# A change to a kernel

A Trainium2 kernel in raw Bass. Each change is traced through the code before it is run; then its result is given, and at the end why.

## The inputs

From the reference program:

~~~python
kernel_name = 'mk_seq_postln_d2_jaxref_r8_69c835'
~~~

The reference program's inputs, by name, type and shape:

~~~text
L0_attn_x: float32 [8, 256, 256]
L0_attn_W_Q: float32 [16, 128, 256]
L0_attn_W_K: float32 [16, 128, 256]
L0_attn_W_V: float32 [16, 128, 256]
L0_attn_W_O: float32 [16, 256, 128]
L0_ffn_gate_w: float32 [256, 32]
L0_ffn_wg: float32 [32, 256, 96]
L0_ffn_wu: float32 [32, 256, 96]
L0_ffn_wd: float32 [32, 96, 256]
L0_ffn_sg: float32 [256, 192]
L0_ffn_su: float32 [256, 192]
L0_ffn_sd: float32 [192, 256]
L1_attn_in_proj_w: float32 [1160, 256]
L1_attn_conv_w: float32 [640, 4]
L1_attn_conv_b: float32 [640]
L1_attn_dt_bias: float32 [8]
L1_attn_A_log: float32 [8]
L1_attn_D: float32 [8]
L1_attn_norm_w: float32 [512]
L1_attn_out_proj_w: float32 [256, 512]
L1_ffn_gate_w: float32 [16, 256]
L1_ffn_expert_up_w: float32 [16, 352, 256]
L1_ffn_expert_down_w: float32 [16, 256, 176]
L1_ffn_shared_up_w: float32 [704, 256]
L1_ffn_shared_down_w: float32 [256, 352]
~~~

## The kernel

This version passes the check below. Parts that the changes do not touch are left out, as marked.

~~~python
from contextlib import ExitStack
import concourse.bass as bass
from concourse import mybir
F32 = mybir.dt.float32
F32R = mybir.dt.float32r
I32 = mybir.dt.int32
ALU = mybir.AluOpType
ACT = mybir.ActivationFunctionType
AX = mybir.AxisListType
P = 128
BATCH, SEQ, D = 8, 256, 256
T = BATCH * SEQ
TILES = T // P
DC = D // P
BANK = 512
LN_EPS = 1e-5
QUAD = 4
QUADS = TILES // QUAD
HEADS, DH = 16, 128
HG = 2
GROUPS = HEADS // HG
PAIRS = BATCH // 2
UNITS = PAIRS * HG * 2
JOBS = 2 * HG + 2
WQ, WK, WV, WO = 0, HG * DC * DH, 2 * HG * DC * DH, 3 * HG * DC * DH
WA = 3 * HG * DC * DH + HG * D
MASKED = -1e9 * DH ** 0.5
SCALE = DH ** -0.5
SEL = 40
OUT = -1e30
SENTINEL = -2e30
TAKEN = -3e30
HALF = P // 2
SLOT = 32
HALVES = 2
HALF_TILES = TILES // HALVES
HALF_T = T // HALVES
BLOCK = 128
BLOCK_BITS = 7
REGION = HALF_T
REGION_BITS = 10
L0 = dict(layer=0, experts=32, width=96, top=6, up=2 * 96)
L1 = dict(layer=1, experts=16, width=176, top=4, groups=4, top_groups=2, up=3 * P)
LAYERS = L0, L1
SHARED = 2
def most_blocks(f):
    return (HALF_T * f["top"] + f["experts"] * (BLOCK - 1)) // BLOCK
# ... lines 48 to 53 left out
ZERO_ROWS = 1792
ZEROED = 6
XS_ROWS = ZERO_ROWS * ZEROED * (GROUPS - 1) // HALVES
assert max(f["last_row"] for f in LAYERS) + BLOCK <= XS_ROWS
E, NH, HP, NS, TAPS = 512, 8, 64, 64, 4
EJ = E // P
CJ = EJ + 1
PT = 2 * SEQ
SSM_EPS = 1e-6
ROW = 3 * P
IN_JOBS = 10
def shared_blocks(f, tiles):
    return [(f, None, t, s) for t in tiles for s in range(SHARED)]
def routed_blocks(f, h):
    return [(f, h, m, None) for m in range(f["blocks"])]
STREAM = shared_blocks(L0, range(TILES))
FIRST = {}
for _f, _h in ((L0, 0), (L0, 1), (L1, 0), (L1, 1)):
    if (_f, _h) == (L1, 0):
        FIRST["shared", 0] = len(STREAM)
        STREAM += shared_blocks(L1, range(HALF_TILES))
    FIRST[_f["layer"], _h] = len(STREAM)
    STREAM += routed_blocks(_f, _h)
FIRST["shared", 1] = len(STREAM)
STREAM += shared_blocks(L1, range(HALF_TILES, TILES))
BLOCKS = len(STREAM)
LAST = {(f["layer"], h): n for n, (f, h, _, _) in enumerate(STREAM)}
SHARED_AT = {(f["layer"], t): n for n, (f, h, t, s) in enumerate(STREAM) if h is None and s == 0}
def is_routed(n):
    return STREAM[n][1] is not None
def gives_output(n):
    return is_routed(n) or STREAM[n][3] == SHARED - 1
ROUTED = [n for n in range(BLOCKS) if is_routed(n)]
ROUTED_OF = {n: r for r, n in enumerate(ROUTED)}
OUTPUTS = [0]
for _n in range(BLOCKS):
    OUTPUTS.append(OUTPUTS[-1] + gives_output(_n))
L0_ROUTED = HALVES * L0["blocks"]
XB_RING, OUT_RING = 4, 4
L1_RING = 4
L0_RING = 2 * L1_RING
def out_place(n):
    f, h, m, _ = STREAM[n]
    before = sum(-(-STREAM[FIRST[k]][0]["blocks"] // 2) for k in ((0, 0), (0, 1), (1, 0), (1, 1)) if FIRST[k] < FIRST[f["layer"], h])
    return before + m // 2, m % 2
def ring_of(r):
    if r < L0_ROUTED:
        return r % L0_RING, r // L0_RING
    r -= L0_ROUTED
    k = r % L1_RING
    return k, len(range(k, L0_ROUTED, L0_RING)) + r // L1_RING
def gathered(f, t):
    return sum(LAYERS[i]["top"] for i in range(2) for u in range(TILES)
               if (i, u) <= (f["layer"], t) and (i * TILES + u) % 2 == (f["layer"] * TILES + t) % 2)
FRONT = 18, 50
SLOTS = 102
SPAN = (FIRST[0, 1], FIRST["shared", 0]), (FIRST["shared", 0], FIRST[1, 1] - 8)
def slots_at(n):
    for h, (a, b) in enumerate(SPAN):
        if a <= n < b:
            for v in range((n - a) * SLOTS // (b - a), (n - a + 1) * SLOTS // (b - a)):
                yield h, v
GATHERED = 0, 3, 6, 9, 18, 21, 27, 31
COMBINED = (4, 5), (7, 8), (10, 11), (13, 14), (25, 26), (28, 29), (32, 34), (37, 38)
TAIL = FIRST[1, 1]
def tail_mix(j):
    return TAIL + 8 + 5 * j if j < HALF_TILES else FIRST["shared", 1] + (5, 8, 10, 12)[j - HALF_TILES]
def load_at(n):
    f, h, m, _ = STREAM[n]
    first = FIRST[f["layer"], h]
    if f is L0:
        weights = first - 5 if h == 0 and m < L0_RING - 1 else n - 6
    else:
        weights = first - 5 if h == 0 and m < L1_RING else n - 3
    return weights, max(n - 6, first - 4 + m // 2)
LOADS = {}
for _n in ROUTED:
    for _kind, _at in zip(("weights", "rows"), load_at(_n)):
        LOADS.setdefault(_at, []).append((_kind, _n))
def weigh_at(f, q):
    return FIRST[0, 0] + 4 + 4 * q if f is L0 else TAIL + (1, 4, 10, 15)[q]
TURNED = {12: [(0, 0)], 13: [(0, 1)], 14: [(1, 0)], 15: [(1, 1)], 18: [(2, 0)], 19: [(2, 1)]}
def program(nc, x_rows, x_cols, attn_w, l0_gate, l1_gate, l0_w, l1_w, l0_shared, l1_shared, in_w_rows, ssm_cols, out_w, out):
    with ExitStack() as ctx:
        def sem(name):
            return ctx.enter_context(nc.semaphore(name))
        def dram(name, shape):
            return nc.dram_tensor(name, shape, F32, kind="Internal").ap()
        def hold(eng, semaphore, count):
            if not isinstance(count, int) or count > 0:
                eng.wait_ge(semaphore, count)
                eng.sem_inc(held, 1)
        held = sem("held")
        def wait(eng, semaphore, count):
            if not isinstance(count, int) or count > 0:
                eng.wait_ge(semaphore, count)
        class Region:
            def __init__(self, at):
                self.at = at
            def __call__(self, name, shape, dt=F32):
                size = 4
                for n in shape[1:]:
                    size *= n
                t = nc.alloc_sbuf_tensor_at(name, shape, dt, offset=self.at)
                self.at += -(-size // 64) * 64
                assert self.at <= nc.sbuf_usable_end, (name, self.at)
                return t
# ... lines 161 to 171 left out
        psum = ctx.enter_context(nc.psum_tensor("psum", [P, 8, BANK], F32))
# ... lines 173 to 200 left out
        S_BANK, PT_BANK, Z_BANK, O_BANK, QKV_BANK = 0, 2, 3, 4, 6
        def passes(a_hi, a_lo, b_hi, b_lo):
            return ((a_hi, b_hi), (a_hi, b_lo), (a_lo, b_hi))
        def attn_schedule(next_group):
            lag_t, lag_v, lag_o = 2, 3, 4
            for i in range(UNITS + lag_o):
                jobs = []
                bp = i // (2 * HG)
                if i < UNITS - 2 * HG:
                    jobs = [(bp + 1, j) for j in ((0, 1), (2,), (3, 4), (5,))[i % 4]]
                elif UNITS - 3 <= i < UNITS - 3 + JOBS and next_group:
                    jobs = [(PAIRS, i - (UNITS - 3))]
                yield i, jobs[:1], jobs[1:], i if i < UNITS else None, *(i - g if 0 <= i - g < UNITS else None for g in (lag_t, lag_v, lag_o))
        def token_tile(bank, i):
            return bank.rearrange("p (b i t) -> p b i t", b=2, i=2)[:, :, i, :]
        def unit(u):
            return u // (2 * HG), u % (2 * HG) // 2, u % 2
# ... lines 218 to 225 left out
        ones, before = res("ones", [P, P]), res("before", [P, P])
# ... lines 227 to 249 left out
        def by_expert(t, f):
            return t[:, :, 0:f["experts"]]
        MIX_RING, DECAY_RING, MIXES = 2, 2, 3
# ... lines 253 to 299 left out
        since_ready, mix_ready, yT_ready, silu_gate_ready = (sem(n) for n in ("since_ready", "mix_ready", "yT_ready", "silu_gate_ready"))
        y_skip_ready, y_ready, square_ready, square_added = (sem(n) for n in ("y_skip_ready", "y_ready", "square_ready", "square_added"))
        sum_ready, mean_ready, out_ready, out_added = (sem(n) for n in ("sum_ready", "mean_ready", "out_ready", "out_added"))
        TURN_BANK, GU_BANK, DOWN_BANK = 0, 1, 3
        A_BANK, B_BANK, C_BANK, D_BANK = 4, 5, 6, 7
        RANK_AT, COUNT_AT, ROWS_AT = P, 2 * P, 2 * P + SLOT
        LAST_OUT = GROUPS * 2 * PAIRS
        tap = lambda j, k: cols[:, j * (TAPS + 1) + k:j * (TAPS + 1) + k + 1]
        at = CJ * (TAPS + 1)
        skip_col = lambda j: cols[:, at + j:at + j + 1]
        norm_col = lambda j: cols[:, at + EJ + j:at + EJ + j + 1]
        dt_bias, a_log = cols[0:NH, at + 2 * EJ:at + 2 * EJ + 1], cols[0:NH, at + 2 * EJ + 1:at + 2 * EJ + 2]
        JOB_DT, JOB_BC, JOB_H, JOB_G = 0, 1, 2, 6
        CONV_OF = {JOB_BC: EJ, **{JOB_H + j: j for j in range(EJ)}}
        def chain(out_ap, pairs, start=True, stop=True, **kw):
            for n, (w, m) in enumerate(pairs):
                last = nc.tensor.matmul(out_ap, w, m, start=start and n == 0, stop=stop and n == len(pairs) - 1, **kw)
            return last
        def per_row(t):
            return t.rearrange("p (i a) -> p i a", a=1)
        def turn_bank(n, q, c):
            if n == 0:
                return A_BANK if q == QUADS - 1 else C_BANK
            if n == 1 and q % 2 == 0:
                return (A_BANK, B_BANK)[c]
            return D_BANK
        def gate_bank(f, q):
            return B_BANK if f["layer"] == 0 and q == QUADS - 1 else D_BANK
        def count_bank(f, h):
            return gate_bank(f, 2 * h + 1)
        def gu_bank(n):
            return GU_BANK + n % 2
        def block_w(n):
            f, _, _, s = STREAM[n]
            if not is_routed(n):
                return shared_w[f["layer"]][:, s, :]
            k, _ = ring_of(ROUTED_OF[n])
            return bw[:, k * f["cols"]:(k + 1) * f["cols"]]
        def proj_bank(k):
            if k >= JOB_G:
                return (A_BANK, B_BANK)[(k - JOB_G) % 2]
            return (A_BANK, B_BANK)[k % 2]
        def hT_bank(t):
            return (A_BANK, B_BANK)[t % 2]
        block = ctx.enter_context(nc.Block())
        @block.sync
        def _(sp):
            def next_group(g):
                sp.wait_ge(aw_split, 4 * (g + 1))
                if isinstance(g, int):
                    sp.dma_start(aw_raw[:], attn_w[g + 1]).then_inc(aw_loaded, 16)
                else:
                    sp.dma_start(aw_raw[:], attn_w[bass.ds(g + 1, 1)].rearrange("a p n -> p (a n)")).then_inc(aw_loaded, 16)
                for k in range(ZEROED):
                    n = ZEROED // HALVES * g + k // HALVES
                    by_part = xs[k % HALVES].rearrange("(n p r) d -> n p (r d)", p=P, r=ZERO_ROWS // P)
                    dst = by_part[n] if isinstance(n, int) else by_part[bass.ds(n, 1)].rearrange("a p w -> p (a w)")
                    sp.dma_start(dst.rearrange("p (a w) -> p a w", w=BANK), zeros[:].to_broadcast([P, ZERO_ROWS // P * D // BANK, BANK])) \
                        .then_inc(xs_zeroed, 16)
            for q in range(PAIRS):
                sp.dma_start(xT_raw[:, :, q * BANK:(q + 1) * BANK],
                             x_cols.rearrange("(c p) t -> p c t", p=P)[:, :, q * BANK:(q + 1) * BANK]).then_inc(xT_loaded[q], 16)
                if q == 0:
                    sp.dma_start(aw_raw[:], attn_w[0]).then_inc(aw_loaded, 16)
            sp.dma_start(x[:], x_rows.rearrange("(i p) d -> p i d", p=P)).then_inc(x_loaded, 16)
            for i, g in enumerate((l0_gate, l1_gate)):
                sp.dma_start(gate_w[i][:], g.rearrange("p c e -> p (c e)")).then_inc(small_loaded, 16)
            sp.dma_start(cols[:], ssm_cols).then_inc(small_loaded, 16)
            for i, w in enumerate((l0_shared, l1_shared)):
                sp.dma_start(shared_w[i][:], w).then_inc(small_loaded, 16)
            sp.dma_start(in_w[:], in_w_rows).then_inc(small_loaded, 16)
            sp.dma_start(ow[:], out_w).then_inc(small_loaded, 16)
            sp.wait_ge(const_ready, 5)
            next_group(0)
            with sp.Fori(1, GROUPS - 2) as g:
                next_group(g)
            next_group(GROUPS - 2)
            rows_of = {}
            def first_row_of(n):
                f, h, m, _ = STREAM[n]
                key = f["layer"], h, m // 8
                if key not in rows_of:
                    if m == 0:
                        sp.wait_ge(rows_known, HALVES * f["layer"] + h + 1)
                    while len(rows_of) > 1:
                        del rows_of[next(iter(rows_of))]
                    a = m // 8 * 8
                    _, rows_of[key] = nc.values_load_multi_w_load_instructions(
                        rows_at[f["layer"]][h][0:1, a:a + 8], engines=[mybir.EngineType.SP], min_val=0, max_val=f["last_row"],
                        skip_runtime_bounds_check_because="a sum over all experts of rows that exist, whoever chose what")
                return rows_of[key][m % 8]
            def weights_load(n):
                f, h, m, _ = STREAM[n]
                r = ROUTED_OF[n]
                row = first_row_of(n)
                k, turn = ring_of(r)
                if r < L0_ROUTED:
                    if r >= L0_RING:
                        sp.wait_ge(b_down_done, ROUTED[r - L0_RING] + 1)
                else:
                    sp.wait_ge(b_down_done, ROUTED[max(r - L1_RING, L0_ROUTED - 1)] + 1)
                sp.dma_start(bw[:, k * f["cols"]:(k + 1) * f["cols"]],
                             expert_w[f["layer"]][bass.ds(row >> REGION_BITS, 1)].rearrange("a p w -> p (a w)")).then_inc(bw_loaded[k], 16)
            def rows_load(n):
                f, h, m, _ = STREAM[n]
                r = ROUTED_OF[n]
                row = first_row_of(n)
                if m == 0:
                    for q in (2 * h, 2 * h + 1):
                        sp.wait_ge(scattered[q], 16 * QUAD * (L0["top"] + f["layer"] * L1["top"]))
                wait(sp, xb_turned, r - XB_RING + 1)
                sp.dma_start(xb[:, r % XB_RING, :], xs[h][bass.ds(row, BLOCK)]).then_inc(xb_loaded[r % XB_RING], 16)
            def block_store(n):
                f, h, m, _ = STREAM[n]
                pair, i = out_place(n)
                if i == 0 and m < f["blocks"] - 1:
                    return
                a = m - i
                sp.wait_ge(b_copied, OUTPUTS[n + 1])
                sp.dma_start(os[f["layer"]][h][a * BLOCK:(m + 1) * BLOCK].rearrange("(i p) d -> p i d", p=P),
                             b_out[:, 2 * (pair % 2):2 * (pair % 2) + i + 1, :]).then_inc(b_stored[pair % 2], 16)
            def later_move(p):
                sp.wait_ge(conv_ready, CJ * p + 1)
                sp.dma_start(later[:], conv[NS:2 * NS, EJ, :]).then_inc(later_moved, 16)
            def rows_store(p):
                sp.wait_ge(rows_ready, p + 1)
                sp.dma_start(decay_dram[p], rows[:].rearrange("h b c -> h (b c)")).then_inc(rows_stored, 16)
            def decay_load(p, hd):
                g = p * NH + hd
                if hd == 0:
                    sp.wait_ge(rows_stored, 16 * p + 16)
                if g >= DECAY_RING:
                    sp.wait_ge(since_ready, g - DECAY_RING + 1)
                sp.dma_start(decay_all[:, g % DECAY_RING, :], decay_dram[p, hd ^ 1].partition_broadcast(P)).then_inc(decay_loaded[g % DECAY_RING], 16)
            def store(q):
                sp.wait_ge(ln_done[3], q + 1)
                sp.dma_start(out.rearrange("(i p) d -> p i d", p=P)[:, QUAD * q:QUAD * (q + 1), :], x[:, QUAD * q:QUAD * (q + 1), :]).then_inc(stored, 16)
            sp.wait_ge(xs_zeroed, 16 * ZEROED * (GROUPS - 1))
            for n in range(BLOCKS + 1):
                for kind, b in LOADS.get(n, ()):
                    if kind == "rows":
                        rows_load(b)
                for kind, b in LOADS.get(n, ()):
                    if kind == "weights":
                        weights_load(b)
                if n >= 1 and is_routed(n - 1):
                    block_store(n - 1)
                for h, v in slots_at(n):
                    for i in range(2):
                        p, o = 2 * h + i, v - FRONT[i]
                        if o == 5:
                            later_move(p)
                        if o == 7:
                            rows_store(p)
                        for hd in range(NH):
                            if o == 9 + (2 * hd if hd >= DECAY_RING else 0):
                                decay_load(p, hd)
                for q in range(2):
                    if n == tail_mix(QUAD * q + 3) + 5:
                        store(q)
            for q in range(2, QUADS):
                store(q)
            sp.wait_ge(stored, 16 * QUADS)
        @block.gpsimd
        def _(pool):
            pool.memset(ident[:], 0.0).then_inc(const_ready, 1)
            pool.memset(causal[:], 0.0).then_inc(const_ready, 1)
            pool.wait_ge(const_ready, 2)
            pool.affine_select(out=ident[:], in_=ident[:], compare_op=ALU.not_equal, fill=1.0, base=0,
                               pattern=[[-1, P]], channel_multiplier=1).then_inc(const_ready, 1)
            pool.affine_select(out=causal[:, P:2 * P], in_=causal[:, P:2 * P], compare_op=ALU.is_ge, fill=MASKED,
                               base=0, pattern=[[-1, P]], channel_multiplier=1).then_inc(const_ready, 1)
            pool.memset(zeros[:], 0.0).then_inc(const_ready, 1)
            def low_part(g, part):
                pool.wait_ge(aw_hi_done, 4 * g + part + 1)
                w = slice(part * WK, (part + 1) * WK)
                pool.tensor_tensor(aw_lo[:, w], aw_raw[:, w], aw_hi[:, w].bitcast(F32), ALU.subtract).then_inc(aw_split, 1)
            def group(g):
                low_part(g, 3)
                for part in range(3):
                    low_part(g + 1, part)
            for part in range(3):
                low_part(0, part)
            for i in range(2):
                pool.memset(choices[i][:], SENTINEL).then_inc(tables_set, 1)
            pool.memset(group_choice[:], SENTINEL).then_inc(tables_set, 1)
            pool.memset(prefix[:], 0.0).then_inc(tables_set, 1)
            pool.memset(ones[:], 1.0).then_inc(tables_set, 1)
            pool.wait_ge(tables_set, 5)
            pool.affine_select(out=before[:], in_=ones[:], compare_op=ALU.is_gt, fill=0.0, base=0,
                               pattern=[[1, P]], channel_multiplier=-1).then_inc(tables_set, 1)
            for i in range(2):
                pool.iota(region_start[i][:], pattern=[[REGION, SLOT]], base=1, channel_multiplier=0,
                          allow_small_or_imprecise_dtypes=True).then_inc(tables_set, 1)
            pool.iota(block_no[:], pattern=[[0, 1]], base=0, channel_multiplier=1, allow_small_or_imprecise_dtypes=True).then_inc(tables_set, 1)
            pool.iota(block_row[:], pattern=[[0, 1]], base=0, channel_multiplier=BLOCK, allow_small_or_imprecise_dtypes=True).then_inc(tables_set, 1)
            group(0)
            with pool.Fori(1, GROUPS - 1) as g:
                group(g)
            low_part(GROUPS - 1, 3)
            latest = []
            def transfer(*args, done, value):
                if latest:
                    pool.wait_ge(*latest.pop())
                pool.indirect_dma_start(*args).then_inc(done, 16)
                latest.append((done, value))
            def scatter(f, q, part=None):
                if part in (None, 0):
                    if f["layer"] == 0 and q == 0:
                        pool.wait_ge(xs_zeroed, 16 * ZEROED * (GROUPS - 1))
                    pool.wait_ge(placed, QUADS * f["layer"] + q + 1)
                earlier = f["layer"] * QUAD * L0["top"]
                rows = [(t, k) for t in range(QUAD * q, QUAD * (q + 1)) for k in range(f["top"])]
                for r, (t, k) in enumerate(rows):
                    if part in (None, r):
                        transfer(xs[q // 2], bass.IndirectOffsetOnAxis(ap=row_of[:, t, k:k + 1], axis=0), x[:, t, :], None,
                                 done=scattered[q], value=16 * (earlier + r + 1))
            def all_stored(f, h):
                pairs = out_place(LAST[f["layer"], h])[0] + 1
                for i in range(2):
                    pool.wait_ge(b_stored[i], 16 * len(range(i, pairs, 2)))
                pool.wait_ge(weighed, QUADS * f["layer"] + 2 * h + 2)
            def gather(f, t, ks):
                i = f["layer"] * TILES + t
                if ks[0] == 0:
                    wait(pool, combined, i - MIX_RING + 1)
                earlier = sum(LAYERS[j // TILES]["top"] for j in range(i % MIX_RING, i, MIX_RING))
                for k in ks:
                    transfer(og[:, i % MIX_RING, k, :], None, os[f["layer"]][t // HALF_TILES],
                             bass.IndirectOffsetOnAxis(ap=back_of[f["layer"]][:, t, k:k + 1], axis=0),
                             done=og_loaded[i % MIX_RING], value=16 * (earlier + k + 1))
            def ssm_constants():
                pool.wait_ge(o_added, LAST_OUT)
                for b in range(2):
                    pool.memset(start_row[:, b, 1, :], 0.0)
                    for i in (0, 2):
                        pool.tensor_copy(start_row[:, b, i, :], ident[:])
                pool.memset(ones_col[:], 1.0).then_inc(start_ready, 1)
            def mixes(p, hd):
                g = NH * p + hd
                pool.wait_ge(since_ready, g + 1)
                pool.wait_ge(gram_copied, 2 * p + 2)
                pool.tensor_tensor(mix[:, g % MIXES], mix[:, g % MIXES], gram[:], ALU.mult).then_inc(mix_ready, 1)
            def square_add(p, j):
                pool.wait_ge(square_ready, EJ * p + j + 1)
                pool.tensor_tensor(square_sum[:], square_sum[:], square[:], ALU.add).then_inc(square_added, 1)
            for q in range(QUADS):
                scatter(L0, q)
                if q == 1:
                    ssm_constants()
            for n in range(FIRST[0, 1], BLOCKS):
                for h, v in slots_at(n):
                    if v == 0:
                        all_stored(L0, h)
                    for j in range(HALF_TILES):
                        if 0 <= v - GATHERED[j] < 3:
                            k = 2 * (v - GATHERED[j])
                            gather(L0, HALF_TILES * h + j, (k, k + 1))
                    for i in range(2):
                        p, o = 2 * h + i, v - FRONT[i]
                        for hd in range(NH):
                            if o == 13 + 2 * hd:
                                mixes(p, hd)
                        for j in range(1, EJ):
                            if o == 20 + 4 * j:
                                square_add(p, j)
                        if i == 0 and 48 <= o < 64:
                            scatter(L1, p, o - 48)
                        if i and o == 48:
                            scatter(L1, p)
                if n == tail_mix(0) - 3:
                    all_stored(L1, 0)
                for j in range(HALF_TILES):
                    if n == tail_mix(j) - 3:
                        gather(L1, j, range(L1["top"]))
            all_stored(L1, 1)
            for t in range(HALF_TILES, TILES):
                gather(L1, t, range(L1["top"]))
        @block.scalar
        def _(act):
            def tokens_high(q):
                act.wait_ge(xT_loaded[q], 16)
                act.activation(xT_hi[:, :, q * BANK:(q + 1) * BANK], xT_raw[:, :, q * BANK:(q + 1) * BANK],
                               ACT.Copy).then_inc(xT_hi_ready, 1)
            def high_part(g, part):
                if part == 0:
                    act.wait_ge(aw_loaded, 16 * g + 16)
                w = slice(part * WK, (part + 1) * WK)
                act.activation(aw_hi[:, w], aw_raw[:, w], ACT.Copy).then_inc(aw_hi_done, 1)
            def qkv_high(g, bp, j):
                n = g * (PAIRS * JOBS) + bp * JOBS + j
                act.wait_ge(qkv_ready, n + 1)
                bank = psum[:, QKV_BANK + j % 2, :]
                if j >= 2 * HG:
                    act.activation(v_hi[:, bp % 2, j - 2 * HG, :], bank[:, 0:HG * DH], ACT.Copy).then_inc(qkv_hi, 1)
                elif j % 2:
                    act.activation(kT_first[:, bp % 2, j // 2], token_tile(bank, 0), ACT.Copy)
                    act.activation(kT_hi[:, bp % 2, j // 2, :], bank, ACT.Copy).then_inc(qkv_hi, 1)
                else:
                    act.activation(qT_hi[:, bp % 2, j // 2], token_tile(bank, 1), ACT.Copy).then_inc(qkv_hi, 1)
            def ln_copy(n, q, c):
                act.wait_ge(lnT_ready[n], 2 * q + c + 1)
                act.activation(xT[:, c, q * BANK:(q + 1) * BANK], psum[:, turn_bank(n, q, c), :], ACT.Copy).then_inc(lnT_copied[n], 1)
            def group(g, next_group, norm):
                for i, jobs, more_jobs, u_s, u_t, u_v, u_o in attn_schedule(next_group):
                    if i == 2:
                        wait(act, o_ready, g * (2 * PAIRS))
                        high_part(g, 3)
                    if 10 <= i < 13 and next_group:
                        act.wait_ge(qkv_ready, (g + 1) * (PAIRS * JOBS) - (3, 2, 0)[i - 10])
                        high_part(g + 1, i - 10)
                    if u_s is not None:
                        u = u_s
                        act.wait_ge(s_masked, g * UNITS + u + 1)
                        if u >= 3:
                            act.wait_ge(pT_ready, g * UNITS + u - 2)
                        act.activation(p_sb[:, u % 3, 0:P], s_sb[:, u % 2, 0:P], ACT.Exp, bias=neg_max[:, u % 3, 0:1], scale=-1.0,
                                       accum_out=row_sum[:, u % 3, 0:1])
                        act.activation(p_sb[:, u % 3, P:3 * P], s_sb[:, u % 2, P:3 * P], ACT.Exp, bias=neg_max[:, u % 3, 1:2], scale=-1.0,
                                       accum_out=row_sum[:, u % 3, 1:2]).then_inc(p_ready, 1)
                    for bp, j in jobs:
                        qkv_high(g, bp, j)
                    if u_t is not None:
                        u = u_t
                        act.wait_ge(pT_ready, g * UNITS + u + 1)
                        act.activation(pT_last[:, u % 2, :], psum[:, PT_BANK, 2 * P:3 * P], ACT.Copy)
                        act.activation(pT_hi[:, u % 2, :], psum[:, PT_BANK, 0:2 * P], ACT.Copy).then_inc(pT_hi_ready, 1)
                    if u_v is not None:
                        u = u_v
                        act.wait_ge(z_ready, g * UNITS + u + 1)
                        act.activation(zT_hi[:, u % 2, :], psum[:, Z_BANK, 0:SEQ], ACT.Copy).then_inc(z_hi_ready, 1)
                    for bp, j in more_jobs:
                        qkv_high(g, bp, j)
                    for q, c in TURNED.get(i, ()) if norm else ():
                        ln_copy(0, q, c)
                    if norm and i == 19:
                        act.wait_ge(small_loaded, 7 * 16)
                        act.activation(a_col[0:NH, :], a_log, ACT.Exp).then_inc(a_exp, 1)
            tokens_high(0)
            for part in range(3):
                high_part(0, part)
            for j in range(JOBS):
                qkv_high(0, 0, j)
                if j < PAIRS - 1:
                    tokens_high(j + 1)
            group(0, True, False)
            with act.Fori(1, GROUPS - 1) as g:
                group(g, True, False)
            group(GROUPS - 1, False, True)
            def scores():
                act.wait_ge(mask_ready, QUADS)
                act.activation(by_expert(score, L0), choices[0][:, :, 0:L0["experts"]], ACT.Sigmoid).then_inc(score_ready, 1)
            def group_scores(q):
                act.wait_ge(shifted, q + 1)
                act.activation(by_expert(score, L1)[:, QUAD * q:QUAD * (q + 1), :], weight[:, :, 0:L1["experts"]], ACT.Exp).then_inc(score_ready, 1)
            def block_turned(n):
                r = ROUTED_OF[n]
                act.wait_ge(xb_turned, r + 1)
                if r >= 2:
                    act.wait_ge(gu_ready, ROUTED[r - 2] + 1)
                act.activation(xbT[:, r % 2].rearrange("p c t -> p (c t)"), psum[:, TURN_BANK, 0:DC * BLOCK], ACT.Copy).then_inc(xbT_ready, 1)
            def block_gate(n):
                f = STREAM[n][0]
                act.wait_ge(gu_ready, n + 1)
                wait(act, bt_ready, n - 1)
                if f["layer"]:
                    act.activation(b_gated[:, n % 2, 0, :], psum[:, gu_bank(n), 0:P], ACT.Silu)
                    act.activation(b_gated[HALF:P, n % 2, 1, :], psum[0:HALF, gu_bank(n), 2 * P:3 * P], ACT.Silu).then_inc(b_gated_ready, 1)
                else:
                    h = slice(0, f["width"])
                    act.activation(b_gated[h, n % 2, 0, :], psum[h, gu_bank(n), 0:P], ACT.Silu).then_inc(b_gated_ready, 1)
            def block_copy(n):
                f, _, t, _ = STREAM[n]
                act.wait_ge(b_down_done, n + 1)
                if is_routed(n):
                    pair, i = out_place(n)
                    if i == 0:
                        wait(act, b_stored[pair % 2], 16 * (pair // 2))
                    to = b_out[:, 2 * (pair % 2) + i, :]
                else:
                    wait(act, combined, t + 1 if f["layer"] else 0)
                    to = acc[:, t, :]
                act.activation(to, psum[:, DOWN_BANK, 0:D], ACT.Copy).then_inc(b_copied, 1)
            def steps_exp(p):
                act.wait_ge(neg_ready, p + 1)
                act.activation(neg_abs, neg_abs, ACT.Exp).then_inc(exp_ready, 1)
            def steps_log(p):
                act.wait_ge(exp_ready, p + 1)
                act.activation(neg_abs, neg_abs, ACT.Ln, bias=1.0).then_inc(log_ready, 1)
            def step_decays(p):
                act.wait_ge(dt_ready, p + 1)
                act.wait_ge(a_ready, 1)
                steps = dt[:].rearrange("h (b t) -> h b t", b=2)
                act.activation(rows[:, :, 0:SEQ], steps, ACT.Exp, scale=a_col[0:NH, :])
                act.activation(rows[:, :, SEQ:ROW], steps[:, :, P:SEQ], ACT.Exp, scale=a_col[0:NH, :]).then_inc(decay_ready, 1)
            def conv_start(p, k):
                i = CONV_OF[k]
                act.wait_ge(proj_ready, IN_JOBS * p + k + 1)
                wait(act, y_skip_ready, EJ * p)
                act.activation(conv[:, i, :], psum[:, proj_bank(k), :], ACT.Identity, bias=tap(i, TAPS), scale=tap(i, TAPS - 1)).then_inc(tap_ready, 1)
            def conv_silu(p, k):
                i = CONV_OF[k]
                act.wait_ge(taps_done, CJ * p + k - JOB_BC + 1)
                act.activation(conv[:, i, :], conv[:, i, :], ACT.Silu).then_inc(conv_ready, 1)
            def gram_copy(p, b):
                act.wait_ge(gram_ready, 2 * p + b + 1)
                wait(act, mix_ready, NH * p)
                act.activation(gram[:, b], psum[:, C_BANK, 0:ROW], ACT.Copy).then_inc(gram_copied, 1)
            def gate_silu(p, w):
                act.wait_ge(proj_ready, IN_JOBS * p + JOB_G + w + 1)
                wait(act, y_ready, EJ * p + w)
                act.activation(silu_gate[:], psum[:, proj_bank(JOB_G + w), :], ACT.Silu).then_inc(silu_gate_ready, 1)
            def squares_of(p, j):
                act.wait_ge(y_ready, EJ * p + j + 1)
                if j == 0:
                    wait(act, sum_ready, p)
                    act.activation(square_sum[:], y[:, j, :], ACT.Square).then_inc(square_ready, 1)
                else:
                    wait(act, square_added, (EJ - 1) * p + j - 1)
                    act.activation(square[:], y[:, j, :], ACT.Square).then_inc(square_ready, 1)
# ... lines 720 to 764 left out
        def _(dve):
            steps = [0]
            def chained(ins):
                steps[0] += 1
                ins.then_inc(dve_step, 1)
                dve.wait_ge(dve_step, steps[0])
            def inverse_root(root, value, tmp):
                chained(dve.tensor_scalar(root.bitcast(I32), value.bitcast(I32), 1, None, ALU.logical_shift_right))
                chained(dve.tensor_scalar(root.bitcast(I32), root.bitcast(I32), -1, 0x5f3759df, ALU.mult, ALU.add))
                for _ in range(3):
                    chained(dve.tensor_tensor(tmp, root, root, ALU.mult))
                    chained(dve.scalar_tensor_tensor(tmp, tmp, -0.5, value, ALU.mult, ALU.mult))
                    chained(dve.scalar_tensor_tensor(root, tmp, 1.5, root, ALU.add, ALU.mult))
            def tokens_low(q):
                dve.wait_ge(xT_hi_ready, q + 1)
                dve.tensor_tensor(xT_lo[:, :, q * BANK:(q + 1) * BANK], xT_raw[:, :, q * BANK:(q + 1) * BANK],
                                  xT_hi[:, :, q * BANK:(q + 1) * BANK].bitcast(F32), ALU.subtract).then_inc(xT_lo_ready, 1)
            def qkv_low(g, bp, j):
# ... lines 783 to 793 left out
                dve.tensor_tensor(lo, of, hi.bitcast(F32), ALU.subtract).then_inc(qkv_lo, 1)
            def ln_stats(q, ready, count):
                dve.wait_ge(ready, count)
                tiles = range(QUAD * q, QUAD * (q + 1))
                for i in tiles:
                    last = dve.bn_stats(stats[:, i, :], x[:, i, :])
                chained(last)
                for i in tiles:
                    last = dve.bn_aggr(mv[:, i, :], stats[:, i, :])
                chained(last)
            def ln_root(q):
                i = slice(QUAD * q, QUAD * (q + 1))
                chained(dve.tensor_scalar(var[:, i], mv[:, i, 1], LN_EPS, None, ALU.add))
                inverse_root(rstd[:, i], var[:, i], rtmp[:, i])
            def ln_rows(n, q):
                for i in range(QUAD * q, QUAD * (q + 1)):
                    last = dve.tensor_scalar(x[:, i, :], x[:, i, :], mv[:, i, 0:1], rstd[:, i:i + 1], ALU.subtract, ALU.mult)
                last.then_inc(ln_done[n], 1)
# ... lines 812 to 887 left out
            def rows_read(f, h):
                dve.wait_ge(rows_turned, HALVES * f["layer"] + h + 1)
                dve.tensor_copy(rows_at[f["layer"]][h][:], psum[0:1, count_bank(f, h), ROWS_AT:ROWS_AT + P]).then_inc(rows_known, 1)
# ... lines 891 to 956 left out
            def group(g, next_group, norm):
                for i, jobs, more_jobs, u_s, u_t, u_v, u_o in attn_schedule(next_group):
                    if u_s is not None:
                        u = u_s
                        if u >= 2:
                            dve.wait_ge(p_ready, g * UNITS + u - 1)
                        hold(dve, s_ready, g * UNITS + u + 1)
                        dve.tensor_tensor_reduce(s_sb[:, u % 2, 0:P], psum[:, S_BANK + u % 2, 0:P], causal[:, P:2 * P], -SCALE, 3e38,
                                                 ALU.add, ALU.min, neg_max[:, u % 3, 0:1])
                        dve.tensor_tensor_reduce(s_sb[:, u % 2, P:3 * P], psum[:, S_BANK + u % 2, P:3 * P], causal[:], -SCALE, 3e38,
                                                 ALU.add, ALU.min, neg_max[:, u % 3, 1:2]).then_inc(s_masked, 1)
                    if 0 <= i - 1 < UNITS:
                        u = i - 1
                        dve.wait_ge(p_ready, g * UNITS + u + 1)
                        dve.reciprocal(row_inv[:, u % 3, :], row_sum[:, u % 3, :]).then_inc(r_ready, 1)
                        dve.wait_ge(r_ready, g * UNITS + u + 1)
                        dve.tensor_scalar(p_sb[:, u % 3, 0:P], p_sb[:, u % 3, 0:P], row_inv[:, u % 3, 0:1], None, ALU.mult)
                        dve.tensor_scalar(p_sb[:, u % 3, P:3 * P], p_sb[:, u % 3, P:3 * P], row_inv[:, u % 3, 1:2], None,
                                          ALU.mult).then_inc(p_scaled, 1)
                    for bp, j in jobs:
                        qkv_low(g, bp, j)
                    if u_t is not None:
                        u = u_t
                        dve.wait_ge(pT_hi_ready, g * UNITS + u + 1)
                        dve.tensor_tensor(pT_lo[:, u % 2, :], psum[:, PT_BANK, 0:2 * P], pT_hi[:, u % 2, :].bitcast(F32),
                                          ALU.subtract).then_inc(pT_lo_ready, 1)
                    if u_v is not None:
                        u = u_v
                        dve.wait_ge(z_hi_ready, g * UNITS + u + 1)
                        dve.tensor_tensor(zT_lo[:, u % 2, :], psum[:, Z_BANK, 0:SEQ], zT_hi[:, u % 2, :].bitcast(F32),
                                          ALU.subtract).then_inc(z_lo_ready, 1)
                    for bp, j in more_jobs:
                        qkv_low(g, bp, j)
                    if u_o is not None and unit(u_o)[1] == HG - 1:
                        bp, _, b = unit(u_o)
                        dve.wait_ge(o_ready, g * (2 * PAIRS) + 2 * bp + b + 1)
                        two = x[:, 4 * bp + 2 * b:4 * bp + 2 * b + 2, :]
                        dve.tensor_tensor(two, psum[:, O_BANK + b, :].rearrange("p (i d) -> p i d", i=2), two, ALU.add).then_inc(o_added, 1)
                    if norm and i in (8, 12, 16):
                        q = (i - 8) // 4
                        ln_stats(q, o_added, (GROUPS - 1) * 2 * PAIRS + 2 * q + 2)
                        ln_root(q)
                    if norm and i in (9, 13, 17):
                        ln_rows(0, (i - 9) // 4)
                    if norm and i in (14, 16):
                        gate_read(L0, (i - 14) // 2)
                        choose(L0, (i - 14) // 2)
                    if norm and i in (15, 18):
                        slots(L0, (i - 15) // 3)
# ... lines 1006 to 1016 left out
            def out_scale():
                dve.wait_ge(small_loaded, 7 * 16)
                for j in range(EJ):
                    dve.tensor_scalar(ow[:, j, :], ow[:, j, :], norm_col(j), None, ALU.mult).then_inc(ow_scaled, 1)
            def steps_dt(p):
                dve.wait_ge(proj_ready, IN_JOBS * p + JOB_DT + 1)
                wait(dve, dtT_ready, p)
                wait(dve, decay_ready, p)
                dve.tensor_scalar(dt[:], psum[0:NH, proj_bank(JOB_DT), :], dt_bias, None, ALU.add).then_inc(dt_read, 1)
                dve.wait_ge(dt_read, p + 1)
                wait(dve, rows_stored, 16 * p)
                chained(dve.tensor_scalar(neg_abs, dt[:], -1.0, None, ALU.mult))
                dve.tensor_tensor(neg_abs, neg_abs, dt[:], ALU.min).then_inc(neg_ready, 1)
            def steps_sum(p):
                dve.wait_ge(log_ready, p + 1)
                dve.scalar_tensor_tensor(dt[:], dt[:], 0.0, neg_abs, ALU.max, ALU.add).then_inc(dt_ready, 1)
            def starts(p):
                dve.wait_ge(decay_ready, p + 1)
                dve.memset(rows[:].rearrange("h b (i c) -> h b i c", i=3)[:, :, 0:3:2, 0:1], 0.0).then_inc(rows_ready, 1)
            def taps(p, k):
                i = CONV_OF[k]
                dve.wait_ge(tap_ready, CJ * p + k - JOB_BC + 1)
                for e in range(1, TAPS):
                    to = conv[:, i, :].rearrange("p (b t) -> p b t", b=2)[:, :, e:SEQ]
                    of = psum[:, proj_bank(k), :].rearrange("p (b t) -> p b t", b=2)[:, :, 0:SEQ - e]
                    ins = dve.scalar_tensor_tensor(to, of, tap(i, TAPS - 1 - e), to, ALU.mult, ALU.add)
                    if e < TAPS - 1:
                        chained(ins)
                ins.then_inc(taps_done, 1)
            def steps_tok(p):
                dve.wait_ge(dtT_ready, p + 1)
                dve.tensor_copy(dt_tok[:], psum[:, C_BANK, 0:4 * NH].rearrange("p (t h) -> p t h", h=NH)).then_inc(dt_tok_ready, 1)
            def h_tokens(p, t):
                dve.wait_ge(dt_tok_ready, p + 1)
                dve.wait_ge(hT_ready, 4 * p + t + 1)
                wait(dve, yT_ready, NH * p)
                dve.tensor_tensor(h_tok[:, t, :].rearrange("p (h c) -> p h c", h=NH),
                                  psum[:, hT_bank(t), :].rearrange("p (h c) -> p h c", h=NH),
                                  dt_tok[:, t, :].rearrange("p (h a) -> p h a", a=1).to_broadcast([P, NH, HP]), ALU.mult).then_inc(h_tok_ready, 1)
            def decays(p, hd):
                g = NH * p + hd
                dve.wait_ge(decay_loaded[g % DECAY_RING], 16 * (g // DECAY_RING) + 16)
                wait(dve, yT_ready, g - MIXES + 1)
                dve.wait_ge(start_ready, 1)
                dve.tensor_tensor_scan(mix[:, g % MIXES].rearrange("p b c -> p (b c)"), decay_all[:, g % DECAY_RING, :],
                                       start_row[:].rearrange("p b i c -> p (b i c)"), 0.0, ALU.mult, ALU.add).then_inc(since_ready, 1)
            def outputs(p, w):
                n = EJ * p + w
                dve.wait_ge(yT_ready, 2 * n + 2)
                wait(dve, out_ready, 2 * p)
                dve.scalar_tensor_tensor(y[:, w, :], conv[:, w, :], skip_col(w), psum[:, C_BANK, :], ALU.mult, ALU.add).then_inc(y_skip_ready, 1)
                dve.wait_ge(y_skip_ready, n + 1)
                dve.wait_ge(silu_gate_ready, n + 1)
                dve.tensor_tensor(y[:, w, :], y[:, w, :], silu_gate[:], ALU.mult).then_inc(y_ready, 1)
            def out_scales(p):
                dve.wait_ge(sum_ready, p + 1)
                ins = dve.tensor_scalar(mean_sq[:], psum[:, C_BANK, 0:4], 1.0 / E, SSM_EPS, ALU.mult, ALU.add)
                ins.then_inc(mean_ready, 1)
                dve.wait_ge(mean_ready, p + 1)
                inverse_root(rms[:], mean_sq[:], rms_tmp[:])
            def out_add(p, b):
                dve.wait_ge(out_ready, 2 * p + b + 1)
                for i in range(2):
                    t = 2 * b + i
                    dve.scalar_tensor_tensor(x[:, QUAD * p + t, :], psum[:, (D_BANK, C_BANK)[b], i * D:(i + 1) * D], rms[:, t:t + 1],
                                             x[:, QUAD * p + t, :], ALU.mult, ALU.add).then_inc(out_added, 1)
# ... lines 1083 to 1186 left out
        def _(pe):
            def qkv_job(g, bp, j):
                n = g * (PAIRS * JOBS) + bp * JOBS + j
                if not isinstance(n, int) or n >= 2:
                    pe.wait_ge(qkv_lo, n - 1)
                if bp % PAIRS == 0 and j in (0, 1, 2 * HG):
# ... lines 1193 to 1214 left out
            def scores(g, u):
                bp, h, b = unit(u)
                pe.wait_ge(qkv_lo, g * (PAIRS * JOBS) + bp * JOBS + 2 * h + 2)
                wait(pe, s_masked, g * UNITS + max(u - 1, 0))
                pe.matmul(psum[:, S_BANK + u % 2, 0:P], qT_first[:, bp % 2, h, b, :], kT_first[:, bp % 2, h, b, :], start=True, stop=True)
                m = slice(b * SEQ, (b + 1) * SEQ)
                chain(psum[:, S_BANK + u % 2, P:3 * P], passes(
                    *(t[:, bp % 2, h, b, :] for t in (qT_hi, qT_lo)), *(t[:, bp % 2, h, m] for t in (kT_hi, kT_lo)))).then_inc(s_ready, 1)
            def transposes(g, u):
                pe.wait_ge(p_scaled, g * UNITS + u + 1)
                wait(pe, pT_lo_ready, g * UNITS + u)
                for i in range(3):
                    last = pe.transpose(psum[:, PT_BANK, i * P:(i + 1) * P], p_sb[:, u % 3, i * P:(i + 1) * P], ident[:])
                last.then_inc(pT_ready, 1)
            def values(g, u):
                bp, h, b = unit(u)
                pe.wait_ge(pT_lo_ready, g * UNITS + u + 1)
# ... lines 1232 to 1252 left out
            def ln_turn(n, q, c):
                bank = turn_bank(n, q, c)
                pe.wait_ge(ln_done[n], q + 1)
                for k in range(QUAD):
                    last = pe.transpose(psum[:, bank, k * P:(k + 1) * P], x[:, QUAD * q + k, c * P:(c + 1) * P], ident[:])
                last.then_inc(lnT_ready[n], 1)
            def gate_logits(f, q):
                gi, e = QUADS * f["layer"] + q, f["experts"]
                pe.wait_ge(small_loaded, 7 * 16)
                pe.wait_ge(lnT_copied[2 * f["layer"]], DC * (q + 1))
                wait(pe, rank_read, gi)
                for i in range(QUAD):
                    t = slice((QUAD * q + i) * P, (QUAD * q + i + 1) * P)
                    last = chain(psum[:, gate_bank(f, q), i * e:(i + 1) * e], [(xT[:, c, t], gate_w[f["layer"]][:, c * e:(c + 1) * e]) for c in range(DC)])
                last.then_inc(logits_ready, 1)
            def rank(f, q):
                gi, e = QUADS * f["layer"] + q, f["experts"]
                u = QUAD * q + q // 2
                pe.wait_ge(tables_set, 10)
                pe.wait_ge(logit_read, gi + 1)
                pe.wait_ge(mask_ready, gi + 1)
                to = psum[:, gate_bank(f, q), RANK_AT:RANK_AT + QUAD * e].rearrange("p (i e) -> p i e", e=e)
                chain(to, ((ones[:], prefix[:, u:u + QUAD, 0:e]), (before[:], mask[:, QUAD * q:QUAD * (q + 1), 0:e]))).then_inc(rank_ready, 1)
            def count(f, h):
                e = f["experts"]
                pe.wait_ge(rank_read, QUADS * f["layer"] + (3 if f["layer"] == 0 and h == 0 else 2 * h + 2))
                pe.matmul(psum[:, count_bank(f, h), COUNT_AT:COUNT_AT + e], ones[:], prefix[:, (HALF_TILES + 1) * h + HALF_TILES, 0:e], start=True, stop=True) \
                    .then_inc(counted, 1)
            def rows_turn(f, h):
                pe.wait_ge(rows_summed, HALVES * f["layer"] + h + 1)
                pe.transpose(psum[0:1, count_bank(f, h), ROWS_AT:ROWS_AT + P], first_row[:], ident[:]).then_inc(rows_turned, 1)
            def group(g, next_group, norm):
                for i, jobs, more_jobs, u_s, u_t, u_v, u_o in attn_schedule(next_group):
                    if u_s is not None:
                        scores(g, u_s)
                    for bp, j in jobs:
                        qkv_job(g, bp, j)
                    if u_t is not None:
                        transposes(g, u_t)
                    if u_v is not None:
                        values(g, u_v)
                    for bp, j in more_jobs:
                        qkv_job(g, bp, j)
                    if u_o is not None:
                        output(g, u_o)
                    for q, c in TURNED.get(i, ()) if norm else ():
                        if q == 0 and c == 0:
                            pe.wait_ge(qkv_lo, GROUPS * PAIRS * JOBS)
                        wait(pe, lnT_copied[0], DC * q + c)
                        ln_turn(0, q, c)
                    if norm and i in (13, 16):
                        gate_logits(L0, (i - 13) // 3)
                    if norm and i in (15, 17):
                        rank(L0, (i - 15) // 2)
# ... lines 1307 to 1313 left out
            def project(p, k):
                part = slice(p * PT, (p + 1) * PT)
                chain(psum[:, proj_bank(k), :], [(in_w[:, k, c, :], xT[:, c, part]) for c in range(DC)]).then_inc(proj_ready, 1)
            def turn_steps(p):
                pe.wait_ge(dt_ready, p + 1)
                for i in range(4):
                    last = pe.transpose(psum[:, C_BANK, i * NH:(i + 1) * NH], dt[:, i * P:(i + 1) * P], ident[0:NH, 0:NH])
                last.then_inc(dtT_ready, 1)
# ... lines 1322 to 1332 left out
            def turns(p, t):
                pe.wait_ge(conv_ready, CJ * (p + 1))
                if t < 2:
                    pe.wait_ge(taps_done, CJ * p + (CJ - 1, CJ)[t])
                else:
                    pe.wait_ge(h_tok_ready, 4 * p + t - 1)
                for j in range(EJ):
                    last = pe.transpose(psum[:, hT_bank(t), j * P:(j + 1) * P], conv[:, j, t * P:(t + 1) * P], ident[:])
                last.then_inc(hT_ready, 1)
# ... lines 1342 to 1356 left out
            def squares(p):
                pe.wait_ge(square_added, (EJ - 1) * (p + 1))
                pe.wait_ge(y_skip_ready, EJ * (p + 1))
                pe.wait_ge(start_ready, 1)
                for t in range(4):
                    last = pe.matmul(psum[:, C_BANK, t:t + 1], square_sum[:, t * P:(t + 1) * P], ones_col[:], start=True, stop=True)
                last.then_inc(sum_ready, 1)
# ... lines 1364 to 1373 left out
            def block_turn(n):
                r = ROUTED_OF[n]
                pe.wait_ge(xb_loaded[r % XB_RING], 16 * (r // XB_RING) + 16)
                wait(pe, xbT_ready, r)
                for c in range(DC):
                    last = pe.transpose(psum[:, TURN_BANK, c * BLOCK:(c + 1) * BLOCK], xb[:, r % XB_RING, c * P:(c + 1) * P], ident[:])
                last.then_inc(xb_turned, 1)
# ... lines 1381 to 1397 left out
            def block_down(n):
                f, _, _, s = STREAM[n]
                pe.wait_ge(bt_ready, n + 1)
                if s in (None, 0):
                    wait(pe, b_copied, OUTPUTS[n])
                w = block_w(n)
                parts = ((slice(0, P), 0), (slice(HALF, P), 1)) if f["layer"] else ((slice(0, f["width"]), 0),)
                pairs = [(b_act[r, n % 2, k, :], w[r, f["down"] + k * D:f["down"] + (k + 1) * D]) for r, k in parts]
                chain(psum[:, DOWN_BANK, 0:D], pairs, start=s in (None, 0), stop=s in (None, SHARED - 1), skip_group_check=True).then_inc(b_down_done, 1)
# ... lines 1407 to 1410 left out
            for n in range(BLOCKS):
# ... lines 1412 to 1425 left out
                if n == 4:
                    gate_logits(L0, 3)
                    count(L0, 0)
                if n == 6:
                    rank(L0, 3)
                    rows_turn(L0, 0)
                if n == 8:
                    count(L0, 1)
                if n == 10:
                    rows_turn(L0, 1)
                for h, v in slots_at(n):
                    for i in range(2):
# ... lines 1438 to 1497 left out
                        if i and o == 48:
                            count(L1, h)
                        if i and o == 50:
                            rows_turn(L1, h)
def lay_out(inputs):
# ... lines 1503 to 1505 left out
    def heads(w):
        return w.reshape(GROUPS, HG, DH, DC, P).transpose(0, 4, 1, 3, 2)
# ... lines 1508 to 1511 left out
    def expert_tiles(gate, up, down, f, most):
        w = np.zeros((most, P, f["cols"]), gate.dtype)
        e, n = len(gate), min(f["width"], P)
        rest = f["width"] - n
        chunks = w[:e, :, 0:f["down"]].reshape(e, P, DC, f["up"])
# ... lines 1517 to 1524 left out
    def routed(f):
        return -(-f["last_row"] // REGION) + 1
    def resident(w):
        return w.transpose(1, 0, 2).reshape(P, -1)
    def by_shared(w, f):
        return w.reshape(D, SHARED, f["width"]).transpose(1, 0, 2)
# ... lines 1531 to 1539 left out
    def tile(w, n):
        return np.pad(w, ((0, n * P - w.shape[0]),) + ((0, 0),) * (w.ndim - 1))
# ... lines 1542 to 1555 left out
def kernel(**inputs):
    import concourse.bacc as bacc
    from concourse.bass_utils import run_bass_kernel_spmd
    nc = bacc.Bacc("TRN2", target_bir_lowering=False, num_devices=1)
    arrays = lay_out(inputs)
    aps = {n: nc.dram_tensor(n, v.shape, mybir.dt.from_np(v.dtype), kind="ExternalInput").ap() for n, v in arrays.items()}
    out = nc.dram_tensor("out", (T, D), F32, kind="ExternalOutput").ap()
    program(nc, **aps, out=out)
    result = run_bass_kernel_spmd(nc, [arrays], core_ids=[0])
    return result.results[0]["out"].reshape(BATCH, SEQ, D)
~~~

## The check

Each version is built for the chip and then run in the instruction-level simulator with its race detector on. The run must end, and the outputs must be finite and agree with the reference within bounds. A version can fail by a data race, a semaphore race, a deadlock, NaN or inf, wrong values, a read of memory that it has not written, or a refusal by the build. The simulator fills memory that was never written with NaN and refuses most reads of bytes that still belong to an earlier tile. The race detector takes semaphore waits and drains, with what follows from them, as order. Queue order serves between TensorE's matmuls and transposes, except in the row-tile case below; on another engine it does not order a compute instruction's write after an earlier compute instruction's read, whatever the distance. It also counts as data races, when nothing orders them, two engines on one PSUM bank and 32-partition quadrant, reads included; two matmuls from different row tiles of one tiling mode into one bank and quadrant; and two Pool instructions in which different Q7 cores both read or both write the same 16 partitions, the cores being counted from each operand's start partition. A wait on an engine's compute instruction covers its earlier compute instructions. Most reads of SBUF or PSUM bytes last written under another tensor's name are refused, padding included.

## Change 1, to the kernel above

~~~diff
--- before.py
+++ after.py
@@ -497,12 +497,15 @@
             with pool.Fori(1, GROUPS - 1) as g:
                 group(g)
             low_part(GROUPS - 1, 3)
-            latest = []
+            latest = {}
             def transfer(*args, done, value):
-                if latest:
-                    pool.wait_ge(*latest.pop())
+                if latest.get("count") == 2:
+                    for semaphore, v in latest["values"]:
+                        pool.wait_ge(semaphore, v)
+                    latest.clear()
                 pool.indirect_dma_start(*args).then_inc(done, 16)
-                latest.append((done, value))
+                latest["values"] = [(s, v) for s, v in latest.get("values", ()) if s is not done] + [(done, value)]
+                latest["count"] = latest.get("count", 0) + 1
             def scatter(f, q, part=None):
                 if part in (None, 0):
                     if f["layer"] == 0 and q == 0:
~~~

### Trace

1. There is one hunk, in the gpsimd block. `latest` becomes a dict. `transfer` waits only when two transfers have been issued since the last wait, then clears the dict. The issue and its `.then_inc(done, 16)` are unchanged. The touched semaphores are `scattered[q]` and `og_loaded[i % MIX_RING]`. The buffers are `xs[h]`, `x`, `row_of`, `og`, `os` and `back_of`. No shape, index or allocation changes.

2. First trips, `scatter(L0, 0)`: `top` is 6 and QUAD is 4, so there are 24 transfers. Transfer 0 finds no count, issues and stores (scattered[0], 16), count 1. Transfer 1 issues; the filter drops the entry of the same semaphore and adds (scattered[0], 32), count 2. Transfer 2 waits for 32, clears, issues, count 1. Both 16s are needed for 32, so dropping 16 loses nothing.

3. Middle trips: four L0 quads give 96 transfers, 24 each, an even number per quad, so no pair crosses quads there. In the loop, `gather` issues two per slot and `scatter(L1, p, o - 48)` issues one, so a pair can be (scattered[0], og_loaded[0]). The filter compares `s is not done`; both entries stay and both are awaited. An odd single only shifts the pairing.

4. Could a shared semaphore let a partial value pass? The Trainium skill warns that two DMAs in flight on one semaphore can make an intermediate count pass early. Pool waits for the total of everything it has issued on that semaphore. SP's `rows_load` waits for `16 * QUAD * (L0["top"] + f["layer"] * L1["top"])`: 384 for L0, 640 for L1, both whole-quad totals. No L0 count exceeds 384 before L1 scatters begin, and those come after the L0 gathers behind `all_stored`. These waits need full totals.

5. On `og_loaded`, tile i and tile i+1 use different semaphores. Tile i+2 reuses the first, and `gather` opens with `wait(pool, combined, i - MIX_RING + 1)`, so tile i has been consumed. The wait in `combine` is left out, so whether it asks for the six-transfer total or a part is unseen.

6. Destinations of an overlapping pair: gathers write `og[:, i % MIX_RING, k, :]`, with k and k+1 in separate columns, and both only read `os`. A tile boundary changes the ring slot. These writes are disjoint.

7. Two scatters in flight both write `xs[q // 2]` at rows from `row_of[:, t, k:k + 1]`. Do their bytes overlap? The rank is a prefix count over one expert's choices, added to a region start, so each (token, choice) should have its own row; the lines of `slots` are left out. The Trainium skill says duplicates within one DMA lose data and that DMAs on one queue are not ordered. With distinct rows, neither order changes a value. A detector that took the whole tensor as written would call this pair a race; with the rows addressed it would not. The printed lines do not settle that, and it remains the main exposure.

8. Zeroing against the pair: SP's zero stores are covered by `xs_zeroed` at 16 * 6 * 7 = 672 before the first L0 scatter. L1 scatters of half h follow `all_stored(L0, h)`, whose stores depend on all routed blocks of that half, hence on their `xs` loads.

9. Did anyone lean on Pool having completed every transfer but one? `out_add` rewrites `x` quads that L0 scatters read. `mixes` for h = 0 come in the span from FIRST[0, 1], after all 96 scatters were issued, so at most the last two, of quad 3, are pending. Quads 0 and 1 are complete. For h = 1, the gathers at v = 0 wait for that last pair first. L1 scatters are complete before L1 gathers, since `all_stored(L1, h)` depends on loads that wait for 640.

10. Deadlock: each deferred wait names a transfer already issued, whose DMA waits for nothing. The gathers that `combined` needs are also already issued. The final one or two transfers are left unawaited by Pool; the last tile's consumer must cover both through the same semaphore.

11. Descriptors: a transfer moves 128 rows of 1 KiB. Two outstanding double a small number; the skill names the carveout limit, and nothing printed approaches it visibly.

12. Weighing: semaphore totals, slot reuse and liveness close. The riskiest new access is the second scatter's write into `xs[q // 2]` beside the first's; the per-choice index `row_of[:, t, k:k + 1]` separates them, if rows are judged as addressed. The forecast is a pass, with a DRAM data race as the leading alternative.

Verdict before the run: it passes the check (chance of passing: 62 in 100).

### Result

The version passed the check. It also gave the right result on a Trainium2 chip.

## Why change 1 passed

A near version failed with a semaphore race:

~~~text
SemaphoreRace: Pool (I-4728) waits for semaphore $157 scattered0 >= 16, which can be met by Pool (I-4722) (incremented it to 16) and also by Pool (I-4725) (incremented it to 32): on hardware the wait may pass after either.
~~~

From that version to this one:

~~~diff
--- before.py
+++ after.py
@@ -498,10 +498,13 @@
                 group(g)
             low_part(GROUPS - 1, 3)
-            latest = []
+            latest = {}
             def transfer(*args, done, value):
-                if len(latest) == 2:
-                    pool.wait_ge(*latest.pop(0))
+                if latest.get("count") == 2:
+                    for semaphore, v in latest["values"]:
+                        pool.wait_ge(semaphore, v)
+                    latest.clear()
                 pool.indirect_dma_start(*args).then_inc(done, 16)
-                latest.append((done, value))
+                latest["values"] = [(s, v) for s, v in latest.get("values", ()) if s is not done] + [(done, value)]
+                latest["count"] = latest.get("count", 0) + 1
             def scatter(f, q, part=None):
                 if part in (None, 0):
~~~

The easiest break was a wait on a count while a later transfer on the same semaphore, not ordered after the counted one, was in flight. In the near version, `if len(latest) == 2:` with `latest.pop(0)` awaited the older of two outstanding transfers. The message shows it: the wait `scattered0 >= 16` can be met by I-4722 (to 16) or by I-4725 (to 32). The DMA page gives the reason: each transfer's engines post separate increments, so a later transfer's can fill an earlier one's count.

Here the filter `if s is not done` keeps only the newest value of a semaphore, and `latest.clear()` follows waits on every value kept. The first wait is for 32, the total of all that Pool has issued on `scattered[0]`, so only both completions meet it. The next is for 64. The rule comes from the message and the DMA page.

The printed SP wait on `scattered`, in `rows_load`, asks for 384 or 640, whole-quad totals. The paired gathers write different `k` columns of `og`. The paired scatters use separate `row_of[:, t, k:k + 1]` indices; that their rows differ rests on `slots`, which is left out.

The trace in hindsight. Steps 2 and 4 decided it: each wait asks for the full issued total.

Step 3 is false in "so a pair can be (scattered[0], og_loaded[0])". Transfers come in even runs: 24 scatters per L0 quad, two per gather slot, 16 per L1 scatter quad, four per L1 gather tile. Every pair therefore shares one semaphore.

Step 9 is false in "For h = 1, the gathers at v = 0 wait for that last pair first": the first gather of h = 0, also at v = 0, already waits for it.

Step 10's "final one or two transfers" is exactly two.

Step 7's doubt about the detector is settled for this run: no race was reported on `xs`. Step 7 leaned on the left-out `slots`; step 5 left the consumer's wait in `combine` open.

To carry over. When a change lets several DMAs that increment one semaphore be in flight, check that every increment which a wait on it does not count is ordered after that wait or after the increments that the wait counts; where the transfers are unordered among themselves, the wait must ask for the total issued so far, not for an earlier transfer's share.
